# A change to a kernel

A Trainium2 kernel in Tile for eight cores. Each change is traced through the code before it is run; then its result is given, and at the end why.

## The inputs

From the reference program:

~~~python
kernel_name = 'mk_xattn_ffn_d1_seqx_r8_776fa1'
_drawn_inputs = setup_float32
def setup_float32(seed: int=0):
    np.random.seed(seed)
    _w = jnp.asarray
    def _rec_inputs():
        import jax
        import jax.numpy as jnp
        _rk = jax.random.key(0)
        x = 7.22e-05 + 1 * jax.random.normal(jax.random.fold_in(_rk, 1), (16, 128, 256), jnp.float32)
        _lenS = 128 - jax.random.randint(jax.random.fold_in(_rk, 7), (16,), 0, max(1, 128 // 4) + 1, jnp.int32)
        _lenS2 = 128 - jax.random.randint(jax.random.fold_in(_rk, 8), (16,), 0, max(1, 128 // 4) + 1, jnp.int32)
        _ctx_512P = jax.random.normal(jax.random.fold_in(_rk, 11), (16, 16, 64), jnp.float32)
        _ctx_512c = jax.random.dirichlet(jax.random.fold_in(_rk, 511), 0.3 * jnp.ones((16,), jnp.float32), (16, 128))
        _ctx_512t = jnp.einsum('bsk,bkd->bsd', _ctx_512c, _ctx_512P)
        _ctx_512t = _ctx_512t * jax.lax.rsqrt(jnp.mean(jnp.square(_ctx_512t)) + 1e-12) * 0.953939
        ctx_512 = -0.000514642 + 1.00011 * (_ctx_512t + 0.3 * jax.random.normal(jax.random.fold_in(_rk, 611), (16, 128, 64), jnp.float32))
        return (x, ctx_512)
    x, ctx_512 = _rec_inputs()
    def _L0_xattn_setup():
        import jax, jax.numpy as jnp
        import numpy as np
        import math
        NUM_Q_HEADS = 32
        NUM_KV_HEADS = 8
        key = jax.random.key(0)
        k1, k2, k3 = jax.random.split(key, 3)
        B, S, E = (2, 256, 256)
        kv_E = NUM_KV_HEADS * (E // NUM_Q_HEADS)
        q = jax.random.normal(k1, (B, S, E), dtype=jnp.float32)
        k = jax.random.normal(k2, (B, S, kv_E), dtype=jnp.float32)
        v = jax.random.normal(k3, (B, S, kv_E), dtype=jnp.float32)
        return {'q': q, 'k': k, 'v': v}
    _L0_xattn_all = _L0_xattn_setup()
    _L0_xattn_in = {k: v for k, v in _L0_xattn_all.items() if k in ()}
    del _L0_xattn_all
    def _L0_ffn_setup():
        import jax, jax.numpy as jnp
        import numpy as np
        NUM_ACT = 2
        key = jax.random.key(0)
        k1, k2, k3, k4, k5 = jax.random.split(key, 5)
        B, S, D, I, E = (4, 64, 256, 512, 8)
        x = jax.random.normal(k1, (B, S, D), dtype=jnp.float32)
        gate_w = jax.random.normal(k2, (E, D), dtype=jnp.float32) * 0.02
        w1 = jax.random.normal(k3, (E, I, D), dtype=jnp.float32) * 0.02
        w2 = jax.random.normal(k4, (E, D, I), dtype=jnp.float32) * 0.02
        w3 = jax.random.normal(k5, (E, I, D), dtype=jnp.float32) * 0.02
        return {'x': x, 'gate_w': gate_w, 'w1': w1, 'w2': w2, 'w3': w3}
    _L0_ffn_all = _L0_ffn_setup()
    _L0_ffn_in = {k: v for k, v in _L0_ffn_all.items() if k in ('gate_w', 'w1', 'w2', 'w3')}
    del _L0_ffn_all
    return {'x': x, 'ctx_512': ctx_512, 'L0_ffn_gate_w': _L0_ffn_in['gate_w'], 'L0_ffn_w1': _L0_ffn_in['w1'], 'L0_ffn_w2': _L0_ffn_in['w2'], 'L0_ffn_w3': _L0_ffn_in['w3']}
def setup_float32(seed=0):
    import zlib
    import numpy as np
    out = dict(_drawn_inputs(seed))
    spreads = {}
    factors = {'L0_ffn_gate_w': 5.254, 'L0_ffn_w1': 4.615, 'L0_ffn_w2': 4.568, 'L0_ffn_w3': 4.567}
    for name, (base, spread) in spreads.items():
        noise = np.random.default_rng([zlib.crc32(name.encode()), seed]).standard_normal(out[name].shape)
        drawn = base * np.exp(spread * noise) if base else spread * noise
        out[name] = jnp.asarray(drawn.astype(out[name].dtype))
    for name, factor in factors.items():
        out[name] = (out[name] * factor).astype(out[name].dtype)
    return out
def setup_inputs():
    return {k: jnp.asarray(v).astype(jnp.bfloat16) for k, v in setup_float32(0).items()}
~~~

## The kernel

This version passes the check below.

~~~python
import numpy as np
import ml_dtypes
from concourse import bass, mybir
AF = mybir.ActivationFunctionType
OP = mybir.AluOpType
AX = mybir.AxisListType
F32 = mybir.dt.float32
F16 = mybir.dt.float16
I32 = mybir.dt.int32
BF = mybir.dt.bfloat16
PSUM = bass.MemoryType.PSUM
R8 = ("core_a", "core_b", "hbm")
SCALE = float(1.0 / np.sqrt(8.0))
K2MAX = 198.0
def input_shard_spec():
    return {
        "x": (R8, None, None),
        "ctx_512": (R8, None, None),
        "L0_ffn_w1": (R8, None, None),
        "L0_ffn_w2": (R8, None, None),
        "L0_ffn_w3": (R8, None, None),
    }
def slow_path(tc, S):
    nc = tc.nc
    V, A, T, G = nc.vector, nc.scalar, nc.tensor, nc.gpsimd
    xs, cs, idf, gT, wall = S["xs"], S["cs"], S["idf"], S["gT"], S["wall"]
    with tc.tile_pool(name="sl", bufs=1) as sl, tc.tile_pool(name="sps", bufs=1, space=PSUM) as sp:
        q = sl.tile([128, 2, 256], F32, name="sq")
        kf = sl.tile([128, 2, 64], F32, name="skf")
        o = sl.tile([128, 2, 256], F32, name="so")
        mv = sl.tile([128, 2, 2], F32, name="smv")
        st = sl.tile([128, 6], F32, name="sst")
        r = sl.tile([128, 2], F32, name="sr")
        x1 = sl.tile([128, 2, 256], F32, name="sx1")
        xT = sl.tile([128, 2, 2, 128], BF, name="sxT")
        xT32 = sl.tile([128, 2, 2, 128], F32, name="sxT32")
        gt = sl.tile([128, 2, 8], F32, name="sgt")
        def ln(dst, src):
            for b in range(2):
                V.bn_stats(st[:], src[:, b, :])
                V.bn_aggr(mv[:, b, :], st[:])
            V.tensor_scalar(r[:], mv[:, :, 1], 1e-5, None, OP.add)
            for b in range(2):
                G.tensor_tensor(r[:, b:b + 1], r[:, b:b + 1], S["mh"], OP.pow)
            for b in range(2):
                V.tensor_scalar(dst[:, b, :], src[:, b, :], mv[:, b, 0:1], r[:, b:b + 1], OP.subtract, OP.mult)
        ln(q, xs)
        V.tensor_copy(kf[:], cs[:])
        qt = sl.tile([8, 5, 128], F32, name="sqt")
        mx = sl.tile([128, 4], F32, name="smx")
        pe = sl.tile([128, 4, 128], F32, name="spe")
        pt = sl.tile([128, 4, 128], F32, name="spt")
        sm = sl.tile([128, 4], F32, name="ssm")
        xk = sl.tile([128, 40], F32, name="sxk")
        ov = sl.tile([128, 32], F32, name="sov")
        ps5 = sp.tile([8, 4, 128], F32, name="sps5")
        ps6 = sp.tile([8, 128], F32, name="sps6")
        pss = sp.tile([128, 4, 128], F32, name="spss")
        pso = sp.tile([128, 4, 8], F32, name="spso")
        for b in range(2):
            with tc.For_i(0, 8, 1) as kh:
                V.tensor_copy(xk[:, 0:32], q[:, b, bass.ds(kh * 32, 32)])
                V.tensor_copy(xk[:, 32:40], kf[:, b, bass.ds(kh * 8, 8)])
                for g in range(4):
                    T.transpose(ps5[:, g, :], xk[:, g * 8:g * 8 + 8], idf)
                T.transpose(ps6[:], xk[:, 32:40], idf)
                V.tensor_copy(qt[:, 0:4, :], ps5[:])
                V.tensor_copy(qt[:, 4, :], ps6[:])
                for g in range(4):
                    T.matmul(pss[:, g, :], qt[:, g, :], qt[:, 4, :], start=True, stop=True)
                V.reduce_max(mx[:], pss[:], axis=AX.X)
                V.tensor_tensor(pe[:], pss[:], mx[:].unsqueeze(2).to_broadcast([128, 4, 128]), OP.subtract)
                A.activation(pe[:], pe[:], AF.Exp, scale=SCALE)
                V.reduce_sum(sm[:], pe[:], axis=AX.X)
                V.reciprocal(sm[:], sm[:])
                for g in range(4):
                    T.transpose(pss[:, g, :], pe[:, g, :], idf)
                V.tensor_copy(pt[:], pss[:])
                for g in range(4):
                    T.matmul(pso[:, g, :], pt[:, g, :], xk[:, 32:40], start=True, stop=True)
                V.tensor_tensor(ov[:].rearrange("p (g d) -> p g d", d=8), pso[:],
                                sm[:].unsqueeze(2).to_broadcast([128, 4, 8]), OP.mult)
                V.tensor_copy(o[:, b, bass.ds(kh * 32, 32)], ov[:])
        V.tensor_tensor(x1[:], o[:], xs[:], OP.add)
        ln(q, x1)
        tp = sp.tile([128, 2, 128], F32, name="stp")
        lg = sp.tile([128, 8], F32, name="slg")
        m8 = sl.tile([128, 8], F32, name="sm8")
        ex = sl.tile([128, 8], F32, name="sex")
        dn = sl.tile([128, 1], F32, name="sdn")
        for b in range(2):
            for k in range(2):
                T.transpose(tp[:, k, :], q[:, b, k * 128:(k + 1) * 128], idf)
            V.tensor_copy(xT32[:, :, b, :], tp[:])
            V.tensor_copy(xT[:, :, b, :], tp[:])
            for k in range(2):
                T.matmul(lg[:], xT32[:, k, b, :], gT[:, k, :], start=(k == 0), stop=(k == 1))
            V.max(m8[:], lg[:])
            V.tensor_scalar(ex[:], lg[:], m8[:, 0:1], None, OP.subtract)
            A.activation(ex[:], ex[:], AF.Exp)
            V.scalar_tensor_tensor(gt[:, b, :], lg[:], m8[:, 1:2], ex[:], OP.is_ge, OP.mult)
            V.reduce_sum(dn[:], gt[:, b, :], axis=AX.X)
            V.reciprocal(dn[:], dn[:])
            V.tensor_scalar(gt[:, b, :], gt[:, b, :], dn[:], None, OP.mult)
        we = sl.tile([128, 4, 768], BF, name="swe")
        ge = sl.tile([128, 2], F32, name="sge")
        s1 = sl.tile([128, 256], BF, name="ss1")
        hT = sl.tile([128, 4, 256], BF, name="shT")
        h13 = sp.tile([128, 2, 256], F32, name="sh13")
        yp = sp.tile([128, 2, 256], F32, name="syp")
        with tc.For_i(0, 8, 1) as e:
            for c in range(4):
                V.tensor_copy(we[:, c, :], wall[c][:, bass.ds(e, 1), :].rearrange("p o f -> p (o f)"))
            V.tensor_copy(ge[:], gt[:, :, bass.ds(e, 1)].rearrange("p b o -> p (b o)"))
            for c in range(4):
                for j in range(2):
                    for k in range(2):
                        T.matmul(h13[:, j, :], we[:, c, (j * 2 + k) * 128:(j * 2 + k + 1) * 128],
                                 xT[:, k].rearrange("p b t -> p (b t)"), start=(k == 0), stop=(k == 1))
                A.activation(s1[:], h13[:, 0, :], AF.Silu)
                V.tensor_tensor(hT[:, c, :], h13[:, 1, :], s1[:], OP.mult)
            for b in range(2):
                for c in range(4):
                    T.matmul(yp[:, b, :], hT[:, c, b * 128:(b + 1) * 128], we[:, c, 512:768], start=(c == 0), stop=(c == 3))
                V.scalar_tensor_tensor(x1[:, b, :], yp[:, b, :], ge[:, b:b + 1], x1[:, b, :], OP.mult, OP.add)
        for b in range(2):
            V.tensor_copy(S["ob"][b][:], x1[:, b, :])
def kernel(tc, ins, outs):
    nc = tc.nc
    x, ctx, gate = ins["x"], ins["ctx_512"], ins["L0_ffn_gate_w"]
    w1, w2, w3 = ins["L0_ffn_w1"], ins["L0_ffn_w2"], ins["L0_ffn_w3"]
    out = outs[0]
    V, A, T, G = nc.vector, nc.scalar, nc.tensor, nc.gpsimd
    ET = mybir.EngineType
    eye = np.eye(128, dtype=np.float32)
    up = np.triu(np.ones((128, 128), np.float32))
    one = np.ones((128, 128), np.float32)
    iot = np.tile(np.arange(1, 129, dtype=np.float32)[None], (128, 1))
    gm = np.zeros((128, 4), np.float32)
    for p in range(128):
        gm[p, (p // 8) % 4] = 1.0
    ca_d = nc.inline_tensor(eye.astype(np.float16), name="c_a")
    cs_d = nc.inline_tensor(np.concatenate([gm, np.full((128, 1), -0.5, np.float32), np.full((128, 1), np.e, np.float32), eye[:, 0:8]], 1).copy(), name="c_s")
    cb_d = nc.inline_tensor(np.concatenate([eye, up, one, iot], 1).astype(ml_dtypes.bfloat16), name="c_b")
    cf_d = nc.inline_tensor(eye.copy(), name="c_f")
    with tc.tile_pool(name="sb", bufs=1) as sb, tc.tile_pool(name="wk", bufs=2) as wk:
        cs = sb.tile([128, 2, 64], BF, name="cs")
        nc.scalar.dma_start(out=cs[:], in_=ctx.rearrange("b p d -> p b d"))
        xs = sb.tile([128, 2, 256], BF, name="xs")
        nc.sync.dma_start(out=xs[:], in_=x.rearrange("b p d -> p b d"))
        cm4 = sb.tile([128, 14], F32, name="cm4")
        nc.scalar.dma_start(out=cm4[:], in_=cs_d[:])
        idh = sb.tile([128, 128], F16, name="idh")
        nc.sync.dma_start(out=idh[:], in_=ca_d[:])
        gw = sb.tile([8, 256], BF, name="gw")
        nc.sync.dma_start(out=gw[:], in_=gate[:, :])
        w1n = sb.tile([128, 4, 256], BF, name="w1n")
        w3n = sb.tile([128, 4, 256], BF, name="w3n")
        w2n = sb.tile([128, 2, 512], BF, name="w2n")
        cb = sb.tile([128, 512], BF, name="cb")
        cf = sb.tile([128, 128], F32, name="cf")
        nc.sync.dma_start(out=cb[:], in_=cb_d[:])
        nc.gpsimd.dma_start(out=w1n[:], in_=w1.rearrange("e (c p) d -> p (e c) d", p=128))
        nc.sync.dma_start(out=w3n[:], in_=w3.rearrange("e (c p) d -> p (e c) d", p=128))
        nc.gpsimd.dma_start(out=w2n[:], in_=w2.rearrange("e (c p) i -> p (e c) i", p=128))
        nc.sync.dma_start(out=cf[:], in_=cf_d[:])
        idb, upt, ones, iota = cb[:, 0:128], cb[:, 128:256], cb[:, 256:384], cb[:, 384:512]
        idf, mh, ebase, id8 = cf[:], cm4[:, 4:5], cm4[:, 5:6], cm4[0:8, 6:14]
        wmine = [sb.tile([128, 768], BF, name=f"wmine{c}") for c in range(4)]
        wall = [sb.tile([128, 8, 768], BF, name=f"wall{c}") for c in range(4)]
        qT = [sb.tile([128, 2, 128], F16, name=f"qT{b}") for b in range(2)]
        kpad = [[sb.tile([128, 4, 128], F16, name=f"kpad{b}{h}") for h in range(2)] for b in range(2)]
        va = sb.tile([128, 2, 8, 9], BF, name="va")
        gT = sb.tile([128, 2, 8], F32, name="gT")
        x1 = sb.tile([128, 2, 256], F32, name="x1")
        xn = [sb.tile([128, 256], BF, name=f"xn{b}") for b in range(2)]
        mk = [sb.tile([128, 8], BF, name=f"mk{b}") for b in range(2)]
        gb = [sb.tile([128, 8], BF, name=f"gb{b}") for b in range(2)]
        P = [sb.tile([128, 8, 128], BF, name=f"P{b}") for b in range(2)]
        ST = [sb.tile([128, 8, 128], BF, name=f"ST{b}") for b in range(2)]
        xg = [sb.tile([128, 2, 512], BF, name=f"xg{h}") for h in range(2)]
        gsl = sb.tile([128, 8], F32, name="gsl")
        ob = [sb.tile([128, 256], BF, name=f"ob{b}") for b in range(2)]
        flag = sb.tile([128, 1], F32, name="flag")
        flags = sb.tile([128, 8, 1], F32, name="flags")
        redo = sb.tile([1, 1], I32, name="redo")
        warm = sb.tile([128, 512], BF, name="warm")
        lgh = [sb.tile([128, 8], F32, name=f"lgh{b}") for b in range(2)]
        m8 = [sb.tile([128, 8], F32, name=f"m8{b}") for b in range(2)]
        r2 = [sb.tile([128, 1], F32, name=f"r2{b}") for b in range(2)]
        mv2 = [sb.tile([128, 2], F32, name=f"mv2{b}") for b in range(2)]
        st2 = [sb.tile([128, 2, 6], F32, name=f"st2{b}") for b in range(2)]
        kmx = sb.tile([1, 1], F32, name="kmx")
        V.memset(warm[:], 0.0)
        G.memset(va[:], 1.0)
        G.memset(flag[:], 0.0)
        ged = [sb.tile([128, 1], F32, name=f"ged{b}") for b in range(2)]
        def gates_a(b):
            d = wk.tile([128, 1], F32, name="gd")
            V.tensor_scalar(d[:], m8[b][:, 1:2], m8[b][:, 0:1], r2[b][:], OP.subtract, OP.mult)
            G.tensor_tensor(ged[b][:], ebase, d[:], OP.pow)
        def gates_b(b):
            g1 = wk.tile([128, 1], F32, name="gg1")
            g2 = wk.tile([128, 1], F32, name="gg2")
            t = wk.tile([128, 8], F32, name="gt")
            V.tensor_scalar(g1[:], ged[b][:], 1.0, None, OP.add)
            V.reciprocal(g1[:], g1[:])
            V.tensor_tensor(g2[:], ged[b][:], g1[:], OP.mult)
            V.tensor_tensor(g1[:], g1[:], g2[:], OP.subtract)
            V.tensor_scalar(t[:], lgh[b][:], m8[b][:, 0:1], g1[:], OP.is_ge, OP.mult)
            V.scalar_tensor_tensor(gb[b][:], mk[b][:], g2[:], t[:], OP.mult, OP.add)
        with tc.tile_pool(name="ps_tr", bufs=1, space=PSUM) as ptr, \
             tc.tile_pool(name="ps_sc", bufs=2, space=PSUM) as psc, \
             tc.tile_pool(name="ps_av", bufs=2, space=PSUM) as pav, \
             tc.collective(replica_groups=[list(range(8))], shared_outs=[w[:] for w in wall], sems=4) as cc, \
             tc.manual_schedule(engines={ET.PE, ET.Activation, ET.DVE, ET.Pool}):
            sm = ptr.tile([128, 512], F32, name="sm")
            nc.scalar.preload_act_table(AF.Exp)
            def dummy(n, dst, w=240, o=144):
                for _ in range(n):
                    T.matmul(dst[:, o:o + w], warm[:, 0:128], warm[:, 0:w], start=True, stop=True)
            dummy(7, sm, 512, 0)
            def w_tr(c):
                tp = ptr.tile([128, 768], BF, name="tr")
                for wi, wn in ((0, w1n), (1, w3n)):
                    for k in range(2):
                        T.transpose(tp[:, (wi * 2 + k) * 128:(wi * 2 + k + 1) * 128], wn[:, c, k * 128:(k + 1) * 128], idb)
                for k in range(2):
                    T.transpose(tp[:, 512 + k * 128:640 + k * 128], w2n[:, k, c * 128:(c + 1) * 128], idb)
                return tp
            def w_send(c, tp, eng):
                (A.copy if eng is A else V.tensor_copy)(wmine[c][:], tp[:])
                return cc.remote_dma_broadcast_einops(wall[c][:], wmine[c][:], remote_sem=cc.sems[c], repeat="R p f -> S p R f")
            csr = cs[:].rearrange("p b (k d) -> p b k d", d=8)
            kd = [wk.tile([128, 8, 4, 8], F16, name="kd") for b in range(2)]
            mv = [wk.tile([128, 2], F32, name="mv") for b in range(2)]
            rs1 = [wk.tile([128, 1], F32, name="rs1") for b in range(2)]
            kps, qps = {}, {}
            def kdup(b):
                V.tensor_copy(kd[b][:], csr[:, b].unsqueeze(2).to_broadcast([128, 8, 4, 8]))
            def ktr(b):
                for hf in range(2):
                    kps[b, hf] = pav.tile([128, 128], F16, name="ops")
                    T.transpose(kps[b, hf][:], kd[b][:, hf * 4:(hf + 1) * 4, :, :].rearrange("p k s d -> p (k s d)"), idh[:])
            def kmul(b, hf, gs, act=False):
                for g in gs:
                    if act:
                        A.activation(kpad[b][hf][:, g], kps[b, hf][:], AF.Copy, scale=cm4[:, g:g + 1])
                    else:
                        V.tensor_scalar(kpad[b][hf][:, g], kps[b, hf][:], cm4[:, g:g + 1], None, OP.mult)
            def qtr(b, pool, nm, copy):
                qps = pool.tile([128, 2, 128], F16, name=nm)
                for hf in range(2):
                    T.transpose(qps[:, hf, :], q[b][:, hf * 128:(hf + 1) * 128], idh[:])
                copy(qT[b][:], qps[:])
            scs, pts, opss = {}, {}, {}
            def qk(i):
                b, hf, rp = i // 4, (i // 2) % 2, i % 2
                sc = scs[i] = psc.tile([128, 2, 512], F32, name="sc")
                for g in range(4):
                    for rr in range(2):
                        r = rp * 2 + rr
                        T.matmul(sc[:, rr, g * 128:(g + 1) * 128],
                                 kpad[b][hf][32 * r:32 * r + 32, g, :],
                                 qT[b][32 * r:32 * r + 32, hf, :],
                                 start=True, stop=True, tile_position=(32 * r, 0))
            def ex(i):
                pts[i] = wk.tile([128, 2, 512], BF, name="pT", bufs=4)
                A.activation(pts[i][:], scs[i][:], AF.Exp, scale=SCALE)
            def new_ops(h):
                if h not in opss:
                    opss[h] = pav.tile([128, 512], F32, name="ops")
                return opss[h]
            def o9(h):
                return opss[h][:, 0:144].rearrange("p (h d) -> p h d", d=9)
            def av(i):
                b, hf, rp = i // 4, (i // 2) % 2, i % 2
                new_ops(i // 2)
                ops = o9(i // 2)
                for rr in range(2):
                    kh = rp * 2 + rr
                    for g in range(4):
                        T.matmul(ops[:, kh * 4 + g, :], pts[i][:, rr, g * 128:(g + 1) * 128], va[:, b, hf * 4 + kh, :], start=True, stop=True)
            xts = {}
            def half_ops(h):
                b, hf = h // 2, h % 2
                ops = o9(h)
                rs = wk.tile([128, 16], F32, name="rs")
                o = wk.tile([128, 16, 8], F32, name="o")
                xh = x1[:, b, hf * 128:(hf + 1) * 128]
                return [
                    lambda: V.reciprocal(rs[:], ops[:, 0:16, 8]),
                    lambda: V.tensor_tensor(o[:], ops[:, 0:16, 0:8], rs[:].unsqueeze(2).to_broadcast([128, 16, 8]), OP.mult),
                    lambda: V.tensor_tensor(xh, o[:].rearrange("p h d -> p (h d)"), xs[:, b, hf * 128:(hf + 1) * 128], OP.add),
                    lambda: V.bn_stats(st2[b][:, hf, :], xh),
                ]
            def half_a(h):
                for f in half_ops(h):
                    f()
            def half_t(h, copy):
                b, hf = h // 2, h % 2
                xps = sm[:, 0:128]
                T.transpose(xps, x1[:, b, hf * 128:(hf + 1) * 128], idf)
                xts[h] = wk.tile([128, 128], F32, name="xT")
                copy(xts[h][:], xps)
            def half_l(h):
                T.matmul(sm[:, 384 + 8 * h:392 + 8 * h], xts[h][:], gT[:, h % 2, :], start=True, stop=True)
            def half_s(h):
                b, hf = h // 2, h % 2
                lg = sm[:, 384 + 8 * h:392 + 8 * h]
                if hf == 0:
                    V.tensor_copy(lgh[b][:], lg)
                else:
                    V.tensor_tensor(lgh[b][:], lgh[b][:], lg, OP.add)
            ve2s, nmr = {}, {}
            def ln2_a(b):
                V.bn_aggr(mv2[b][:], st2[b][:].rearrange("p h s -> p (h s)"))
            def ln2_b(b):
                ve2s[b] = wk.tile([128, 1], F32, name="ve2")
                V.tensor_scalar(ve2s[b][:], mv2[b][:, 1:2], 1e-5, None, OP.add)
                G.tensor_tensor(r2[b][:], ve2s[b][:], mh, OP.pow)
            def xnorm_a(b):
                nmr[b] = wk.tile([128, 1], F32, name="nmr")
                V.tensor_scalar(nmr[b][:], mv2[b][:, 0:1], -1.0, r2[b][:], OP.mult, OP.mult)
            def xnorm_b(b):
                A.activation(xn[b][:], x1[:, b, :], AF.Identity, scale=r2[b][:], bias=nmr[b][:])
            def top2_a(b):
                V.max(m8[b][:], lgh[b][:])
            def top2_b(b):
                V.tensor_scalar(mk[b][:], lgh[b][:], m8[b][:, 1:2], None, OP.is_ge)
            pos = {}
            def cums(b):
                cums_a(b)
                cums_b(b)
            def cums_b(b):
                cps = sm[:, 416 + 8 * b:424 + 8 * b]
                pos[b] = wk.tile([128, 8], BF, name="pos")
                V.tensor_tensor(pos[b][:], cps, mk[b][:], OP.mult)
            def cums_a(b):
                cps = sm[:, 416 + 8 * b:424 + 8 * b]
                if b:
                    T.matmul(cps, ones, mk[0][:], start=True, stop=False)
                T.matmul(cps, upt, mk[b][:], start=(b == 0), stop=True)
            def hot(b, e0, e1, eng=V):
                n = e1 - e0
                eng.tensor_tensor(P[b][:, e0:e1, :], iota.unsqueeze(1).to_broadcast([128, n, 128]),
                                pos[b][:, e0:e1].unsqueeze(2).to_broadcast([128, n, 128]), OP.is_equal)
            def gather(hf, gx, bs):
                for k in range(2):
                    for b in bs:
                        T.matmul(gx[:, k, :], xn[b][:, k * 128:(k + 1) * 128],
                                 P[b][:, hf * 4:(hf + 1) * 4, :].rearrange("p e s -> p (e s)"), start=(b == 0), stop=(b == 1))
            st = [wk.tile([128, 6], F32, name="st") for b in range(2)]
            ve = [wk.tile([128, 1], F32, name="ve") for b in range(2)]
            q = [wk.tile([128, 256], F16, name="q") for b in range(2)]
            V.bn_stats(st[0][:], xs[:, 0, :])
            V.bn_aggr(mv[0][:], st[0][:])
            V.tensor_scalar(ve[0][:], mv[0][:, 1:2], 1e-5, None, OP.add)
            G.tensor_tensor(rs1[0][:], ve[0][:], mh, OP.pow)
            kdup(0)
            kdup(1)
            ktr(0)
            dummy(2, sm)
            V.bn_stats(st[1][:], xs[:, 1, :])
            kmul(0, 1, range(2), act=True)
            V.tensor_scalar(q[0][:], xs[:, 0, :], mv[0][:, 0:1], rs1[0][:], OP.subtract, OP.mult)
            kmul(0, 0, range(4))
            qtr(0, ptr, "tr", A.copy)
            dummy(2, sm)
            kmul(0, 1, range(2, 4), act=True)
            V.bn_aggr(mv[1][:], st[1][:])
            V.tensor_scalar(ve[1][:], mv[1][:, 1:2], 1e-5, None, OP.add)
            G.tensor_tensor(rs1[1][:], ve[1][:], mh, OP.pow)
            gmn = wk.tile([8, 1], F32, name="gmn")
            gwc = wk.tile([8, 256], F32, name="gwc")
            qk(0)
            ex(0)
            qk(1)
            ex(1)
            ktr(1)
            dummy(4, sm)
            kmul(1, 0, range(4))
            V.tensor_scalar(q[1][:], xs[:, 1, :], mv[1][:, 0:1], rs1[1][:], OP.subtract, OP.mult)
            kmul(1, 1, range(4))
            G.tensor_copy(va[:, :, :, 0:8], csr)
            qtr(1, pav, "ops", V.tensor_copy)
            V.reduce_sum(gmn[:], gw[:], axis=AX.X)
            ks = wk.tile([128, 128], F32, name="ks")
            G.tensor_scalar(gmn[:], gmn[:], 1.0 / 256, None, OP.mult)
            G.tensor_scalar(gwc[:], gw[:], gmn[:], None, OP.subtract)
            G.tensor_tensor(ks[:], cs[:].rearrange("p b f -> p (b f)"), cs[:].rearrange("p b f -> p (b f)"), OP.mult)
            qk(2)
            ex(2)
            av(0)
            dummy(4, opss[0])
            tp0 = w_tr(0)
            inc = w_send(0, tp0, V)
            qk(3)
            ex(3)
            av(1)
            dummy(2, new_ops(1))
            half_a(0)
            for k in range(2):
                T.transpose(sm[:, 432 + 8 * k:440 + 8 * k], gwc[:, k * 128:(k + 1) * 128], id8)
            V.tensor_copy(gT[:].rearrange("p k e -> p (k e)"), sm[:, 432:448])
            qk(4)
            ex(4)
            av(2)
            dummy(4, opss[1])
            qk(5)
            ex(5)
            av(3)
            half_t(0, V.tensor_copy)
            tp1 = w_tr(1)
            half_a(1)
            qk(6)
            ex(6)
            av(4)
            half_l(0)
            dummy(3, opss[2])
            half_s(0)
            w_send(1, tp1, V)
            half_t(1, V.tensor_copy)
            qk(7)
            ex(7)
            av(5)
            half_l(1)
            dummy(2, new_ops(3))
            f = half_ops(2)
            f[0]()
            half_s(1)
            f[1]()
            top2_a(0)
            f[2]()
            top2_b(0)
            f[3]()
            ln2_a(0)
            av(6)
            dummy(3, opss[3])
            av(7)
            cums_a(0)
            half_t(2, V.tensor_copy)
            ln2_b(0)
            gx = {(0, k): psc.tile([128, 512], F32, name="sc") for k in range(2)}
            gx.update({(1, k): pav.tile([128, 512], F32, name="ops") for k in range(1)})
            tp2 = w_tr(2)
            f = half_ops(3)
            f[0]()
            cums_b(0)
            f[1]()
            f[2]()
            xnorm_a(0)
            f[3]()
            w_send(2, tp2, A)
            half_l(2)
            dummy(2, gx[0, 0])
            half_t(3, A.copy)
            xnorm_b(0)
            ln2_a(1)
            half_s(2)
            ln2_b(1)
            dummy(3, gx[0, 0])
            hot(0, 0, 4)
            xnorm_a(1)
            xnorm_b(1)
            half_l(3)
            half_s(3)
            top2_a(1)
            top2_b(1)
            nc.scalar.preload_act_table(AF.Silu)
            dummy(2, gx[0, 0])
            tp3 = w_tr(3)
            cums(1)
            hot(1, 0, 4)
            hot(0, 4, 8)
            hot(1, 4, 8)
            w_send(3, tp3, A)
            gx[1, 1] = pav.tile([128, 512], F32, name="ops")
            def gather(hf, b):
                for k in range(2):
                    T.matmul(gx[hf, k][:], xn[b][:, k * 128:(k + 1) * 128],
                             P[b][:, hf * 4:(hf + 1) * 4, :].rearrange("p e s -> p (e s)"), start=(b == 0), stop=(b == 1))
            gather(0, 0)
            dummy(2, sm)
            gather(0, 1)
            gather(1, 0)
            gather(1, 1)
            for hf in range(2):
                A.copy(xg[hf][:, 0, :], gx[hf, 0][:])
                V.tensor_copy(xg[hf][:, 1, :], gx[hf, 1][:])
            gates_a(0)
            gates_a(1)
            for c in range(4):
                cc.wait_inc(cc.sems[c], inc, acquire=[wall[c][:]])
        with tc.tile_pool(name="ps_h", bufs=4, space=PSUM) as ph, \
             tc.tile_pool(name="ps_y", bufs=1, space=PSUM) as py, \
             tc.manual_schedule(engines={ET.PE, ET.Activation, ET.DVE, ET.Pool}):
            ypt = [py.tile([128, 2, 256], F32, name=f"y{i}") for i in range(4)]
            def up_unit(c, hf):
                h1 = ph.tile([128, 4, 128], F32, name="h")
                h3 = ph.tile([128, 4, 128], F32, name="h")
                for j in range(4):
                    e = hf * 4 + j
                    for hh, o0 in ((h1, 0), (h3, 256)):
                        for k in range(2):
                            T.matmul(hh[:, j, :], wall[c][:, e, o0 + k * 128:o0 + (k + 1) * 128],
                                     xg[hf][:, k, j * 128:(j + 1) * 128], start=(k == 0), stop=(k == 1))
                s1 = wk.tile([128, 4, 128], BF, name="s1")
                A.activation(s1[:], h1[:], AF.Silu)
                hT = wk.tile([128, 4, 128], BF, name="hT")
                V.tensor_tensor(hT[:], h3[:], s1[:], OP.mult)
                return c, hf, hT
            def down_unit(c, hf, hT):
                for j in range(4):
                    e = hf * 4 + j
                    T.matmul(ypt[e // 2][:, e % 2, :], hT[:, j, :], wall[c][:, e, 512:768],
                             start=(c == 0 and e % 2 == 0), stop=(c == 3 and e % 2 == 1))
            prev = None
            for c in range(4):
                for hf in range(2):
                    cur = up_unit(c, hf)
                    if prev:
                        down_unit(*prev)
                    prev = cur
                    if c == 0 and hf == 1:
                        gates_b(0)
                        gates_b(1)
                if c == 2:
                    for b in range(2):
                        tp = ph.tile([128, 8, 128], BF, name="h")
                        for e in range(8):
                            T.transpose(tp[:, e, :], P[b][:, e, :], idb)
                        V.tensor_copy(ST[b][:], tp[:])
                    gsp = ph.tile([128, 8], F32, name="h")
                    for e in range(8):
                        for b in range(2):
                            T.matmul(gsp[:, e:e + 1], P[b][:, e, :], gb[b][:, e:e + 1], start=(b == 0), stop=(b == 1))
                    V.tensor_copy(gsl[:], gsp[:])
                    cnt = ph.tile([128, 8], F32, name="h")
                    for b in range(2):
                        T.matmul(cnt[:], ones, mk[b][:], start=(b == 0), stop=(b == 1))
                    kr = wk.tile([128, 16], F32, name="kr")
                    km = wk.tile([128, 1], F32, name="km")
                    V.reduce_sum(kr[:], ks[:].rearrange("p (k d) -> p k d", d=8), axis=AX.X)
                    V.reduce_max(km[:], kr[:], axis=AX.X)
                    cm = wk.tile([1, 1], F32, name="cm")
                    V.reduce_max(cm[:], cnt[0:1, :], axis=AX.X)
                    V.tensor_scalar(cm[:], cm[:], 128.5, None, OP.is_gt)
                    kp = ph.tile([1, 128], F32, name="h")
                    T.transpose(kp[:], km[:], idf)
                    V.reduce_max(kmx[:], kp[:], axis=AX.X)
                    V.scalar_tensor_tensor(flag[0:1, :], kmx[:], K2MAX, cm[:], OP.is_gt, OP.add)
            down_unit(*prev)
            ysb = [sb.tile([128, 256], BF, name=f"ysb{e}") for e in range(8)]
            for e in range(8):
                if e // 2 % 2:
                    V.tensor_scalar(ysb[e][:], ypt[e // 2][:, e % 2, :], gsl[:, e:e + 1], None, OP.mult)
                else:
                    A.activation(ysb[e][:], ypt[e // 2][:, e % 2, :], AF.Copy, scale=gsl[:, e:e + 1])
            fin = [ph.tile([128, 256], F32, name="h") for b in range(2)]
            every = [sb.tile([128, 8, 256], BF, name=f"every{b}") for b in range(2)]
            for hf in range(2):
                for b in range(2):
                    for e in range(hf * 4, hf * 4 + 4):
                        T.matmul(fin[b][:], ST[b][:, e, :], ysb[e][:], start=(e == 0), stop=(e == 7))
            ov = out.rearrange("(r b) p d -> p r b d", b=2)
            def publish(src, fl=False):
                with tc.collective(replica_groups=[list(range(8))], shared_outs=[t[:] for t in every] + [flags[:]] * fl, sems=2 + fl) as cc:
                    if fl:
                        incf = cc.remote_dma_broadcast_einops(flags[:], flag[:], remote_sem=cc.sems[2], repeat="R p f -> S p R f")
                    for b in range(2):
                        src(b)
                        inc = cc.remote_dma_broadcast_einops(every[b][:], ob[b][:], remote_sem=cc.sems[b], repeat="R p f -> S p R f")
                    for b in range(2):
                        cc.wait_inc(cc.sems[b], inc, acquire=[every[b][:]])
                    if fl:
                        cc.wait_inc(cc.sems[2], incf, acquire=[flags[:]])
                nc.sync.dma_start(out=ov[:, :, 0, :], in_=every[0][:])
                nc.scalar.dma_start(out=ov[:, :, 1, :], in_=every[1][:])
            publish(lambda b: V.tensor_tensor(ob[b][:], fin[b][:], x1[:, b, :], OP.add), True)
            V.reduce_max(redo[:], flags[0:1, :, 0], axis=AX.X)
        slow = nc.values_load(redo[:], min_val=0, max_val=2)
        with tc.If(slow != 0):
            slow_path(tc, dict(xs=xs, cs=cs, idf=idf, mh=mh, gT=gT, wall=wall, ob=ob))
            publish(lambda b: None)
~~~

## The check

Each version is built for the chip and then run in the instruction-level simulator with its race detector on. The run must end, and the outputs must be finite and agree with the reference within bounds. A version can fail by a data race, a semaphore race, a deadlock, NaN or inf, wrong values, a read of memory that it has not written, or a refusal by the build. The simulator fills memory that was never written with NaN and refuses most reads of bytes that still belong to an earlier tile. Tile gives a tile its slot at its first write; tiles of one tag take their slots in the order in which the code first writes them, while other ready work may be reordered; a deadlock over slots is found when the kernel is built. The race detector takes semaphore waits and drains, with what follows from them, as order. Queue order serves between TensorE's matmuls and transposes, except in the row-tile case below; on another engine it does not order a compute instruction's write after an earlier compute instruction's read, whatever the distance. It also counts as data races, when nothing orders them, two engines on one PSUM bank and 32-partition quadrant, reads included; two matmuls from different row tiles of one tiling mode into one bank and quadrant; and two Pool instructions in which different Q7 cores both read or both write the same 16 partitions, the cores being counted from each operand's start partition. A wait on an engine's compute instruction covers its earlier compute instructions. Most reads of SBUF or PSUM bytes last written under another tensor's name are refused, padding included.

## Change 1, to the kernel above

~~~diff
--- before.py
+++ after.py
@@ -184,6 +184,8 @@
         flag = sb.tile([128, 1], F32, name="flag")
         flags = sb.tile([128, 8, 1], F32, name="flags")
         redo = sb.tile([1, 1], I32, name="redo")
+        cnti = sb.tile([1, 8], I32, name="cnti")
+        cntf = sb.tile([1, 8], F32, name="cntf")
         warm = sb.tile([128, 512], BF, name="warm")
         lgh = [sb.tile([128, 8], F32, name=f"lgh{b}") for b in range(2)]
         m8 = [sb.tile([128, 8], F32, name=f"m8{b}") for b in range(2)]
@@ -194,21 +196,23 @@
         V.memset(warm[:], 0.0)
         G.memset(va[:], 1.0)
         G.memset(flag[:], 0.0)
-        ged = [sb.tile([128, 1], F32, name=f"ged{b}") for b in range(2)]
+        ged = sb.tile([128, 2], F32, name="ged")
         def gates_a(b):
             d = wk.tile([128, 1], F32, name="gd")
             V.tensor_scalar(d[:], m8[b][:, 1:2], m8[b][:, 0:1], r2[b][:], OP.subtract, OP.mult)
-            G.tensor_tensor(ged[b][:], ebase, d[:], OP.pow)
-        def gates_b(b):
-            g1 = wk.tile([128, 1], F32, name="gg1")
-            g2 = wk.tile([128, 1], F32, name="gg2")
-            t = wk.tile([128, 8], F32, name="gt")
-            V.tensor_scalar(g1[:], ged[b][:], 1.0, None, OP.add)
+            G.tensor_tensor(ged[:, b:b + 1], ebase, d[:], OP.pow)
+        def gates_b():
+            g1 = wk.tile([128, 2], F32, name="gg1")
+            g2 = wk.tile([128, 2], F32, name="gg2")
+            t = [wk.tile([128, 8], F32, name="gt") for b in range(2)]
+            V.tensor_scalar(g1[:], ged[:], 1.0, None, OP.add)
             V.reciprocal(g1[:], g1[:])
-            V.tensor_tensor(g2[:], ged[b][:], g1[:], OP.mult)
+            V.tensor_tensor(g2[:], ged[:], g1[:], OP.mult)
             V.tensor_tensor(g1[:], g1[:], g2[:], OP.subtract)
-            V.tensor_scalar(t[:], lgh[b][:], m8[b][:, 0:1], g1[:], OP.is_ge, OP.mult)
-            V.scalar_tensor_tensor(gb[b][:], mk[b][:], g2[:], t[:], OP.mult, OP.add)
+            for b in range(2):
+                V.tensor_scalar(t[b][:], lgh[b][:], m8[b][:, 0:1], g1[:, b:b + 1], OP.is_ge, OP.mult)
+            for b in range(2):
+                V.scalar_tensor_tensor(gb[b][:], mk[b][:], g2[:, b:b + 1], t[b][:], OP.mult, OP.add)
         with tc.tile_pool(name="ps_tr", bufs=1, space=PSUM) as ptr, \
              tc.tile_pool(name="ps_sc", bufs=2, space=PSUM) as psc, \
              tc.tile_pool(name="ps_av", bufs=2, space=PSUM) as pav, \
@@ -470,10 +474,13 @@
             nc.scalar.preload_act_table(AF.Silu)
             dummy(2, gx[0, 0])
             tp3 = w_tr(3)
-            cums(1)
+            cums_a(1)
+            for b in range(2):
+                T.matmul(sm[:, 448:456], ones, mk[b][:], start=(b == 0), stop=(b == 1))
+            cums_b(1)
             hot(1, 0, 4)
-            hot(0, 4, 8)
-            hot(1, 4, 8)
+            V.tensor_copy(cntf[:], sm[0:1, 448:456])
+            V.tensor_scalar(cnti[:], cntf[:], 1.0, 128.0, OP.max, OP.min)
             w_send(3, tp3, A)
             gx[1, 1] = pav.tile([128, 512], F32, name="ops")
             def gather(hf, b):
@@ -483,19 +490,23 @@
             gather(0, 0)
             dummy(2, sm)
             gather(0, 1)
+            gates_a(0)
+            gates_a(1)
+            A.copy(xg[0][:, 0, :], gx[0, 0][:])
+            V.tensor_copy(xg[0][:, 1, :], gx[0, 1][:])
+            hot(0, 4, 8)
+            hot(1, 4, 8)
             gather(1, 0)
             gather(1, 1)
-            for hf in range(2):
-                A.copy(xg[hf][:, 0, :], gx[hf, 0][:])
-                V.tensor_copy(xg[hf][:, 1, :], gx[hf, 1][:])
-            gates_a(0)
-            gates_a(1)
+            A.copy(xg[1][:, 0, :], gx[1, 0][:])
+            V.tensor_copy(xg[1][:, 1, :], gx[1, 1][:])
             for c in range(4):
                 cc.wait_inc(cc.sems[c], inc, acquire=[wall[c][:]])
         with tc.tile_pool(name="ps_h", bufs=4, space=PSUM) as ph, \
              tc.tile_pool(name="ps_y", bufs=1, space=PSUM) as py, \
              tc.manual_schedule(engines={ET.PE, ET.Activation, ET.DVE, ET.Pool}):
             ypt = [py.tile([128, 2, 256], F32, name=f"y{i}") for i in range(4)]
+            nreg = []
             def up_unit(c, hf):
                 h1 = ph.tile([128, 4, 128], F32, name="h")
                 h3 = ph.tile([128, 4, 128], F32, name="h")
@@ -503,8 +514,10 @@
                     e = hf * 4 + j
                     for hh, o0 in ((h1, 0), (h3, 256)):
                         for k in range(2):
-                            T.matmul(hh[:, j, :], wall[c][:, e, o0 + k * 128:o0 + (k + 1) * 128],
-                                     xg[hf][:, k, j * 128:(j + 1) * 128], start=(k == 0), stop=(k == 1))
+                            o_ap, x_ap = hh[:, j, :], xg[hf][:, k, j * 128:(j + 1) * 128]
+                            if c:
+                                o_ap, x_ap = o_ap.shape_from_register(nreg[e]), x_ap.shape_from_register(nreg[e])
+                            T.matmul(o_ap, wall[c][:, e, o0 + k * 128:o0 + (k + 1) * 128], x_ap, start=(k == 0), stop=(k == 1))
                 s1 = wk.tile([128, 4, 128], BF, name="s1")
                 A.activation(s1[:], h1[:], AF.Silu)
                 hT = wk.tile([128, 4, 128], BF, name="hT")
@@ -519,32 +532,35 @@
             for c in range(4):
                 for hf in range(2):
                     cur = up_unit(c, hf)
+                    if c == 0 and hf == 1:
+                        _, vals = nc.values_load_multi_w_load_instructions(
+                            cnti[:], engines=[ET.PE], min_val=1, max_val=128,
+                            skip_runtime_bounds_check_because="DVE clamps the counts to 1..128")
+                        for e in range(8):
+                            nreg.append(T.shape_register(e))
+                            T.move_shape([nreg[e]], [[(1, vals[e])]])
                     if prev:
                         down_unit(*prev)
                     prev = cur
                     if c == 0 and hf == 1:
-                        gates_b(0)
-                        gates_b(1)
-                if c == 2:
-                    for b in range(2):
+                        gates_b()
+                    if c == 1:
                         tp = ph.tile([128, 8, 128], BF, name="h")
                         for e in range(8):
-                            T.transpose(tp[:, e, :], P[b][:, e, :], idb)
-                        V.tensor_copy(ST[b][:], tp[:])
+                            T.transpose(tp[:, e, :], P[hf][:, e, :], idb)
+                        A.copy(ST[hf][:], tp[:])
+                if c == 2:
                     gsp = ph.tile([128, 8], F32, name="h")
                     for e in range(8):
                         for b in range(2):
                             T.matmul(gsp[:, e:e + 1], P[b][:, e, :], gb[b][:, e:e + 1], start=(b == 0), stop=(b == 1))
                     V.tensor_copy(gsl[:], gsp[:])
-                    cnt = ph.tile([128, 8], F32, name="h")
-                    for b in range(2):
-                        T.matmul(cnt[:], ones, mk[b][:], start=(b == 0), stop=(b == 1))
                     kr = wk.tile([128, 16], F32, name="kr")
                     km = wk.tile([128, 1], F32, name="km")
                     V.reduce_sum(kr[:], ks[:].rearrange("p (k d) -> p k d", d=8), axis=AX.X)
+                    cm = wk.tile([1, 1], F32, name="cm")
+                    V.reduce_max(cm[:], cntf[:], axis=AX.X)
                     V.reduce_max(km[:], kr[:], axis=AX.X)
-                    cm = wk.tile([1, 1], F32, name="cm")
-                    V.reduce_max(cm[:], cnt[0:1, :], axis=AX.X)
                     V.tensor_scalar(cm[:], cm[:], 128.5, None, OP.is_gt)
                     kp = ph.tile([1, 128], F32, name="h")
                     T.transpose(kp[:], km[:], idf)
~~~

### Trace

1. The diff, in order.
 - New SBUF tiles: `cnti` [1,8] I32 and `cntf` [1,8] F32.
 - `ged` becomes one [128,2] tile. `gates_b` handles both blocks, with tags `gg1`, `gg2` [128,2] and `gt` twice.
 - After `tp3`, `cums(1)` is split, with a count matmul into `sm[:, 448:456]`. `hot(0,4,8)` and `hot(1,4,8)` move later. DVE writes `cntf`, then `cnti`.
 - The gather is split: half 0 is copied out to `xg[0]` first, then the late `hot` calls run, then half 1.
 - `up_unit` for `c` of 1 to 3 gives its matmul output and moving operand a runtime column count from `nreg[e]`.
 - At `c == 0 and hf == 1`, PE loads eight values and sets eight shape registers.
 - The transposes of `P` move to `c == 1`, one block per `hf`, evacuated by ScalarE. The `cnt` tile under tag `h` is removed, and `cm` is reduced from `cntf`.

2. The counts. `T.matmul(sm[:, 448:456], ones, mk[b][:], start=(b == 0), stop=(b == 1))` adds the column sums of both masks. Does the start disturb a live group in that bank? `cums_a(1)` issued its start=True and start=False pair just before, so that sum is complete. By the Trainium skill's PSUM page a first matmul clears bits and not data, so columns 424:432 keep their result for `cums_b(1)`. Logits 384:416 and the router transposes at 432:448 were read earlier. Columns 448:456 are outside the later `dummy(2, sm)`, which writes 144:384. No overlap.

3. The DVE reads of `sm` against PE. `cums_b(1)` and the `cntf` copy read the bank while PE goes on to `dummy(2, sm)`. Both are accesses to one tracked tile, and Tile orders two engines on one bank. `manual_schedule` fixes the order but leaves the dependencies tracked. This closes with those generated waits.

4. `V.tensor_scalar(cnti[:], cntf[:], 1.0, 128.0, OP.max, OP.min)`: counts are integers up to 256, exact in fp32, and the result is 1 to 128 as I32. `cntf` stays unclamped, so the 128.5 test on `cm` still sees an overflow. The flag keeps its meaning.

5. Reordered gather. `gather(0, b)` reads `P[b][:, 0:4]`, written by `hot(0,0,4)` and `hot(1,0,4)` before it. `gather(1, b)` reads `P[b][:, 4:8]`, written by the two late `hot` calls placed before it. `pos` has two slots and two tiles, both live. `gx[1,1]` is still allocated before use. Could DVE and PE wait in a circle? DVE copies `gx[0,1]` after `gather(0,1)`, then runs `hot`, then PE runs `gather(1,·)`. The chain runs one way, so it closes.

6. Gates. Pool writes `ged[:, b:b + 1]` for b = 0, then 1, in the same 128 partitions, so each Q7 core keeps its own. DVE reads all of `ged` in `gates_b()`, after both. `t` is two tiles under `gt` with two slots. The scalars `g1[:, b:b + 1]` and `g2[:, b:b + 1]` are [128,1] F32. Legal and written.

7. Registers. For `c = 0`, `if c:` is false, so `nreg` is not indexed. At `c = 0, hf = 1`, eight entries are appended after `up_unit(0, 1)`. At `c = 1`, `nreg[e]` exists for e of 0 to 7. Who wrote `cnti`? DVE did, in the previous block. The builder's rules for `shape_from_register` and `move_shape` are not printed; nothing shown makes them illegal, and the Trainium skill does not say.

8. Slots of tag `h`, 4 slots of one bank each, in first-write order.
 - c=0 hf=0: h1 in s0, h3 in s1. c=0 hf=1: s2, s3. All four are written over the full 512 columns.
 - c=1 hf=0: h1 in s0, h3 in s1, then `tp` in s2.
 - c=1 hf=1: s3, s0, then `tp` in s1.
 - c=2 hf=0: s2, s3. c=2 hf=1: s0, s1. `gsp` in s2, `kp` in s3.
 - c=3: s0, s1, then s2, s3. `fin` in s0 and s1.
 Each predecessor is released by an ACT or DVE read that does not depend on a later tile, so no circle over slots appears.

9. Runtime width. At c=1 hf=0, expert e=0 with count n writes `hh[:, 0, :]` only in columns 0 to n-1. The reader is unchanged: `A.activation(s1[:], h1[:], AF.Silu)` takes all 4 × 128 columns. Is every column written under the new `h1`? Each core has 256 tokens and each token picks two experts, so the eight counts sum to about 512, a mean of 64. All eight being 128 or more would need at least 1024. At least one expert has n < 128, with any data.

10. With n = 64 as an example, columns 64 to 127 of `h1[:, j, :]` are written by no c=1 instruction. Who wrote them last? The c=0 hf=0 tile in s0 did, under another tile's name. Do the static access patterns matter? The matmul moves only the register's count, so the bytes past it keep their old owner. The `start` flag clears written-bits and writes no data there. Nothing memsets `h1` or `h3`.

11. Are the values harmful? Step 8 shows every slot holding finite fp32 from c=0, or bf16 0/1 pairs from `tp`, which are small finite words. The stale columns become rows n to 127 of the `down_unit` result. `gsl` is zero for an empty position, because `P` has no one there, and the matching rows of `ST` are zero. So the stale data is multiplied by zero and the sum stays right. Wrong values and NaN are therefore not the fault; the design leans on leftover finite data.

12. The check's rule is about the read itself: most reads of bytes last written under another tensor's name are refused, padding included. The Silu of c=1 hf=0 reads such bytes, as does `V.tensor_tensor(hT[:], h3[:], s1[:], OP.mult)` on h3. That happens on every schedule, since step 9 holds for any data.

13. Transposes at `c == 1`. `P[hf]` is complete in both halves by then. `A.copy(ST[hf][:], tp[:])` reads a fully written bank and writes BF to SBUF. `ST` is first used for `fin`, later. `V.reduce_max(cm[:], cntf[:], axis=AX.X)` reads a written [1,8] tile. Nothing found.

14. Weighing. Order, slots and arithmetic close. What does not close is the full-width read of `h1` and `h3` after register-width writes from c=1 on. It is certain in execution if ownership follows the bytes really written. The remaining doubt is whether the simulator credits a register-shaped write with its full static extent, in which case the version would pass; a build refusal of the new operands is a smaller possibility. The forecast is a refused read of another tile's data, first met at the Silu of c=1 hf=0.

Verdict before the run: it reads memory that it has not written, or goes out of bounds (chance of passing: 27 in 100).

### Result

The version read memory that it had not written, or went out of bounds.

~~~text
concourse.bass_interp.WorkerFailure: Worker process crashed during simulation: 2 (exit code 1), 3 (exit code 1), 4 (exit code 1), 6 (exit code 1), 7 (exit code 1)
Worker 2 raised RuntimeError: Attempt to read data for psum tensor h_711 (id: 36) accessed memory that's potentially conflicting with
- h_610 (line 511, id: 32)
(The other workers' errors are in this exception's `raised`, and on stderr.)
~~~

## Trying a fix

Steps 9, 10 and 12 found this fault. `h_711` is likely the c=1, hf=0 `h1` and `h_610`, made at line 511, its slot's previous `h1`. A static-width `k == 0` matmul writes all columns of `h1` and `h3`; `k == 1` keeps the register.

~~~diff
--- before.py
+++ after.py
@@ -516,5 +516,5 @@
                         for k in range(2):
                             o_ap, x_ap = hh[:, j, :], xg[hf][:, k, j * 128:(j + 1) * 128]
-                            if c:
+                            if c and k:
                                 o_ap, x_ap = o_ap.shape_from_register(nreg[e]), x_ap.shape_from_register(nreg[e])
                             T.matmul(o_ap, wall[c][:, e, o0 + k * 128:o0 + (k + 1) * 128], x_ap, start=(k == 0), stop=(k == 1))
~~~

For each expert the first matmul now covers 128 columns, so Silu and the product read only bytes of their own tile; the second adds over the first n. Columns past n of `xg` are zero, so the sums stay exact. No tile, slot or instruction is added. The stop flag covers only n columns, but `ypt` is already read in columns that never got one. The remaining risk is a later fault that the crash hid, such as register ordering or slots. Chance of passing: 82 in 100.

The patched version passed the check.

The run confirms that a static `k == 0` write makes the full-width reads legal and that no later fault was hidden; the patched version was not run on a chip. The patch cures the fault. For `c` of 1 to 3 it gives up the register width on the first of each pair of matmuls and keeps it on the second. The code shows no other register-width write to mend. The change's other hunks were tested together with it.

## Why change 1 failed

The deciding rule comes from the check: most reads of bytes last written under another tensor's name are refused, whatever their values. Before the change, four static 128-column outputs covered each `h1` and `h3`. On a chip the leftovers would be finite values of earlier tiles and would not reach the output, since `gsl` and the matching rows of `ST` are zero. Only the checker objects, by the code; not run on a chip.

The trace in hindsight. The forecast was right, and steps 9, 10 and 12 decided it. Steps 12 and 14 say slightly too much: step 9 puts at least one of the eight experts below 128, but not necessarily one of the four that `c = 1`, `hf = 0` handles, so for some data the first such read could come at `hf = 1`. Step 9's "with any data" is also too strong: `OP.is_ge` keeps every logit that ties with the second largest, so exact ties in enough tokens could lift all eight counts to 128 or more. The result settles step 14's doubt: the simulator does not credit a register-shaped write with its full static extent, and the build accepted the new operands, which step 7 left open. The first-met read that step 14 gives, the Silu of `c = 1`, `hf = 0`, stays likely; the message does not name the reading instruction. The patched version passed with the slots of step 8 unchanged.

To carry over. When a write's width becomes a runtime count, compare it with the width every later reader takes, and find which instruction, if any, writes the remaining columns under the same tile's name.
